# A change to a kernel

A Trainium2 kernel in raw Bass for eight cores. Each change is traced through the code before it is run; then its result is given, and at the end why.

## The inputs

The reference program's inputs, by name, type and shape, before any split over the cores:

~~~text
L0_attn_x: float32 [32, 512, 256]
L0_attn_ln_w: float32 [256]
L0_attn_ln_b: float32 [256]
L0_attn_w_xproj: float32 [256, 192]
L0_attn_w_dt: float32 [64, 256]
L0_attn_b_dt: float32 [256]
L0_attn_A_log: float32 [256, 64]
L0_attn_Dp: float32 [256]
L0_attn_w_out: float32 [256, 256]
L0_ffn_Win: float32 [256, 64]
L0_ffn_bin_: float32 [64]
L0_ffn_W1: float32 [64, 16]
L0_ffn_b1: float32 [64, 16]
L0_ffn_W2: float32 [64, 16]
L0_ffn_b2: float32 [64]
L0_ffn_Wout: float32 [64, 256]
L0_ffn_bout: float32 [256]
~~~

## The kernel

This version passes the check below. Parts that the changes do not touch are left out, as marked.

~~~python
import concourse.bass as bass
from concourse import mybir
from contextlib import ExitStack
F32 = mybir.dt.float32
BF16 = mybir.dt.bfloat16
ALU = mybir.AluOpType
ACT = mybir.ActivationFunctionType
AX = mybir.AxisListType
class Signal:
    def __init__(self, handle, per_tile, tiles):
        self.handle, self.per_tile, self.tiles = handle, per_tile, tiles
class Step:
    setup = None
    def __init__(self, r):
        self.r = r
    def of(self, signal, tile, count=None):
        per = signal.per_tile
        value = min(per * (self.r + tile) + (per if count is None else count), per * signal.tiles)
        return (signal.handle, value) if value > 0 else (self.setup.handle, 1)
def build(nc, x, per_row, x_proj, dt_proj, out_proj, bout, out, NS, M, INNER):
    TOKENS, D = x.shape
    P = 128
    H2 = D // P
    RANK = dt_proj.shape[0] - 1
    SEQ = 512
    TILES = TOKENS // P
    TC = 64
    CHUNKS = TOKENS // TC
    SEQ_TILES = SEQ // P
    G = 4
    QD = P // G
    QT = TC // G
    PARTS = 3 * H2
    TERMS = 3 * PARTS
    W = TC + 1
    UNITS = 8
    UC = P // UNITS
    NK = INNER // 2
    EPS = 1e-5
    WEIGHT_LOADS = 4
    LEAD, LAG = 3, 2
    RING = 5
    C_RING = 4
    STATS_X, NORM_X, TURN_LN, SCALE_XD, TURN_HAT, SCALE_XN = 0, 2, 4, 4, 7, 7
    PROJECT_DT_B, COPY_DT_B, PROJECT_C, COPY_C, SUM_DT, TAKE_T = 11, 11, 13, 13, 15, 15
    EXP_T, LN_U, RECIP_U, TURN_DX_FIRST, TURN_DX, DX_COPY = 0, 2, 3, 4, 8, 9
    HAT_ON_POOL = 0
    FIRST_INPUTS = (3, 3, 4, 5, 7, 9, 11, 12)
    Y_TURN, PLACE_C = 2, 3
    MIX, ADD_X = (14, 15), 14
    LAST_Y_PARTS, LAST_Y_SUM = 2, (8, 11)
    LAST_Y, LAST_MIX, LAST_TILE = 4, 6, {7: (0, 1), 8: (2, 3), 10: (4, 5)}
    TURN_X1, COPY_X1, SUM_S, COPY_S, HIDDEN = 2, 3, 5, 5, (5, 6, 7, 8)
    SUM_G, BIAS_G, SUM_F, ADD_X1 = (8, 10), 10, 12, 12
    assert H2 * NS == P and H2 * M == P and UC * TC == 1024
    ctx = ExitStack()
    with ctx:
        def sb(name, shape, dt=F32):
            return ctx.enter_context(nc.sbuf_tensor(name, shape, dt))
        def sig(name, per_tile=1):
            return Signal(ctx.enter_context(nc.semaphore(name)), per_tile, TILES)
        delta_dram = nc.dram_tensor("delta_parts", (TILES, PARTS, P * P), BF16, kind="Internal").ap()
        dx_dram = nc.dram_tensor("dx_parts", (TILES, PARTS, P * P), BF16, kind="Internal").ap()
        b_dram = nc.dram_tensor("b_parts", (TILES, PARTS, P * P), BF16, kind="Internal").ap()
        a_dram = nc.dram_tensor("a_parts", (1, PARTS, P * P), BF16, kind="Internal").ap()
        state = sb("state", [P, 2, P, W])
        decay = sb("decay", [P, 4, UC, W])
        a_rows = sb("a_rows", [P, QD, P], BF16)
        b_rows = sb("b_rows", [P, 2, QT, P], BF16)
        delta_rows = sb("delta_rows", [P, 2, G, QD // 2, TC], BF16)
        dx_rows = sb("dx_rows", [P, 2, G, QT, P], BF16)
        c_cols = sb("c_cols", [P, 2, TC, 32])
# ... lines 73 to 78 left out
        sp_ln = sb("sp_ln", [P, H2, P])
        sp_e = sb("sp_e", [P, H2, P])
        sp_u = sb("sp_u", [P, H2, P])
        sp_c = sb("sp_c", [P, H2, P])
        sp_r = sb("sp_r", [P, H2, P])
        delta_parts = sb("delta_parts_sb", [P, 3, H2, P], BF16)
        dx_parts = sb("dx_parts_sb", [P, H2, 3, P], BF16)
        b_parts = sb("b_parts_sb", [P, 3, H2, P], BF16)
        dx_tok = sb("dx_tok", [P, H2, P])
        b_tok = sb("b_tok", [P, NS])
        c_t = sb("c_t", [P, C_RING, P])
        dtr_t = sb("dtr_t", [RANK + 1, P])
        y_tok = sb("y_tok", [P, P])
        z_t = sb("z_t", [P, H2, P])
        x_res = sb("x_res", [P, D])
        x1 = sb("x1", [P, D])
        x1_ln = sb("x1_ln", [P, D])
        x1_t = sb("x1_t", [P, H2, P])
        s_t = sb("s_t", [P, P])
        hidden = sb("hidden", [P, NK, P])
        g_t = sb("g_t", [P, P])
        y_out = sb("y_out", [P, D])
        stats = sb("stats", [P, 3, 6])
        moments = sb("moments", [P, 3, 2])
        rstd = sb("rstd", [P, 3, 2])
        wdt_sb = sb("wdt_sb", [RANK + 1, D])
        bout_sb = sb("bout_sb", [P, D])
        ident = sb("ident", [P, P])
        w2_diag = sb("w2_diag", [P, NK, M])
        g_bias = sb("g_bias", [P, 1])
        def parts_of(packed, shapes):
            views, at = [], 0
            for a, b in shapes:
                views.append(packed[:, at:at + a * b].rearrange("p (a b) -> p a b", a=a))
                at += a * b
            assert at == packed.shape[1]
            return views
        per_row_sb = sb("per_row_sb", list(per_row.shape))
        A_log_sb, by_half, by_pair, b1w2, b2_bin = parts_of(
            per_row_sb, ((H2, NS), (3, H2), (3, NK), (2, INNER), (1, 2)))
        x_proj_sb = sb("x_proj_sb", list(x_proj.shape))
        wx_sb, wc_sb = parts_of(x_proj_sb, ((H2, RANK + NS), (H2, P)))
        out_proj_sb = sb("out_proj_sb", list(out_proj.shape))
        wout_sb, win_sb, fout_sb = parts_of(out_proj_sb, ((H2, D), (H2, P), (1, D)))
        minus_half = sb("minus_half", [P, 1])
        def ps(name, shape):
            return ctx.enter_context(nc.psum_tensor(name, shape, F32))
        exponent_ps = ps("exponent_ps", [P, 1024])
        input_ps = ps("input_ps", [P, 1024])
        y_ps = ps("y_ps", [P, 512])
        tr_ps = ps("tr_ps", [P, 512])
        proj_ps = ps("proj_ps", [P, 512])
        post_ps = ps("post_ps", [P, 512])
        (per_row_loaded, weights_loaded, ident_zeroed, ident_made, rows_zeroed, a_rows_zeroed, c_zeroed,
         setup_dve, setup_act, setup_done, a_split, a_written, a_loaded, ffn_setup, diag_made, ffn_ready) = (
            sig(name, 0) for name in (
                "per_row_loaded", "weights_loaded", "ident_zeroed", "ident_made", "rows_zeroed", "a_rows_zeroed",
                "c_zeroed", "setup_dve", "setup_act", "setup_done", "a_split", "a_written", "a_loaded", "ffn_setup",
                "diag_made", "ffn_ready"))
        exponent_filled = sig("exponent_filled", 16)
        decay_made = sig("decay_made", 16)
        input_filled = sig("input_filled", 16)
        input_placed = sig("input_placed", 16)
        scanned = sig("scanned", 16)
        carried = sig("carried", 4)
        c_placed = sig("c_placed", 4)
        y_summed = sig("y_summed", 2)
        y_copied = sig("y_copied", 2)
        y_turned = sig("y_turned", 2)
        z_made = sig("z_made", 2)
        b_written = sig("b_written", 64)
        delta_written = sig("delta_written", 32)
        dx_written = sig("dx_written", 64)
        delta_loaded = [sig(f"delta_loaded{h}", 128) for h in range(2)]
        rows_loaded = [sig(f"rows_loaded{k}", 128) for k in range(2)]
        x_loaded = sig("x_loaded", 16)
        normed = sig("normed", 5)
# ... lines 156 to 162 left out
        t_taken = sig("t_taken", 2)
        e_made = sig("e_made")
        ln_made = sig("ln_made")
        r_made = sig("r_made")
        softplus_steps = sig("softplus_steps", 7)
        delta_split = sig("delta_split", 5)
        dx_turned = sig("dx_turned")
        dx_copied = sig("dx_copied")
        dx_split = sig("dx_split", 5)
        b_split = sig("b_split", 6)
        res_loaded = sig("res_loaded", 16)
        mixed = sig("mixed")
        x1_steps = sig("x1_steps", 3)
        x1_normed = sig("x1_normed", 3)
        x1_biased = sig("x1_biased")
        x1_turned = sig("x1_turned")
        x1_copied = sig("x1_copied")
        s_summed = sig("s_summed")
        hidden_steps = sig("hidden_steps", 1 + NK)
        g_summed = sig("g_summed")
        g_made = sig("g_made")
        f_summed = sig("f_summed")
        out_made = sig("out_made")
        out_stored = sig("out_stored", 16)
        def is_tile(j):
            return 0 <= j < TILES
        def is_chunk(c):
            return 0 <= c < CHUNKS
        def slot_before(st, k, s):
            if s > 0:
                return st, k, s - 1
            return (st, 0, UNITS - 1) if k else (Step(st.r - 1), 1, UNITS - 1)
        def first_chunk(st, k):
            return 2 * st.r + k + 1 == 0
        def first_input_ps(s):
            return exponent_ps if s % 2 == 0 else input_ps
        def last_chunk(st, k):
            return 2 * st.r + k == CHUNKS - 1
        def exponent_of(st, k, s):
            return input_ps if last_chunk(st, k) and s % 2 else exponent_ps
        def first_units(st, slot):
            return [u for u in range(UNITS) if st.r == -1 and FIRST_INPUTS[u] == slot]
        def y_slot(st, k, after):
            return UNITS * k + after if st.r < TILES or k == 0 else LAST_Y + after // 2
        def mix_slot(st, h):
            return MIX[h] if st.r < TILES else LAST_MIX
        def add_x_slot(st):
            return ADD_X if st.r < TILES else LAST_MIX
        def post_of(st, tile):
            return post_ps if st.r + tile < TILES - 1 else input_ps[:, 512:]
        def x1_of(st, tile):
            return x1 if st.r + tile < TILES - 1 else x_in
        def run_finish(finish, st, slot):
            if st.r > TILES and slot in sum(LAST_TILE.values(), ()):
                return
            finish(st, slot)
            for s in LAST_TILE.get(slot, ()) if st.r == TILES else ():
                finish(Step(TILES + 1), s)
        def run_steps(step):
            for i in range(-LEAD, TILES + LAG):
                step(Step(i))
        def every_part_thrice(dram):
            return dram.unsqueeze(1).broadcast_to([PARTS, 3, dram.shape[1]])
        def all_parts_thrice(dram):
            return dram.unsqueeze(0).broadcast_to([3, PARTS, dram.shape[1]])
        def token_group(dram, g):
            return dram[:, g * 2 * QT * P:(g + 1) * 2 * QT * P].rearrange("r (q c) -> q r c", c=P)
        def normalise(eng, st, n, src, dst, signal, tile):
            eng.wait_ge(*st.of(signal, tile, 2))
            eng.tensor_scalar(dst[:, :], src[:, :], moments[:, n, 0:1], rstd[:, n, 1:2],
                              ALU.subtract, ALU.mult).then_inc(signal.handle, 1)
        OLD = LEAD - 1
        def softplus_u(eng, st):
            eng.wait_ge(*st.of(e_made, OLD))
            eng.tensor_scalar(sp_u[:, :, :], sp_e[:, :, :], 1.0, None, ALU.add).then_inc(softplus_steps.handle, 1)
        def softplus_rest_of_u(eng, st):
            eng.wait_ge(*st.of(softplus_steps, OLD, 1))
            eng.tensor_scalar(sp_c[:, :, :], sp_u[:, :, :], -1.0, None, ALU.add).then_inc(softplus_steps.handle, 1)
            eng.wait_ge(*st.of(softplus_steps, OLD, 2))
            eng.tensor_tensor(sp_c[:, :, :], sp_c[:, :, :], sp_e[:, :, :], ALU.subtract)\
               .then_inc(softplus_steps.handle, 1)
        def softplus_sum(eng, st):
            eng.wait_ge(*st.of(r_made, OLD))
            eng.wait_ge(*st.of(softplus_steps, OLD, 3))
            eng.tensor_tensor(sp_c[:, :, :], sp_c[:, :, :], sp_r[:, :, :], ALU.mult).then_inc(softplus_steps.handle, 1)
            eng.wait_ge(*st.of(softplus_steps, OLD, 4))
            eng.tensor_tensor(sp_c[:, :, :], sp_ln[:, :, :], sp_c[:, :, :], ALU.subtract)\
               .then_inc(softplus_steps.handle, 1)
            eng.wait_ge(*st.of(softplus_steps, OLD, 5))
            eng.tensor_tensor(sp_t[:, :, :], sp_t[:, :, :], sp_c[:, :, :], ALU.add).then_inc(softplus_steps.handle, 1)
            eng.wait_ge(*st.of(softplus_steps, OLD, 6))
            eng.tensor_tensor(sp_e[:, :, :], sp_t[:, :, :], xn_t[:, :, :], ALU.mult).then_inc(softplus_steps.handle, 1)
        def split(eng, st, rest, parts, signal):
            for a in range(3):
                if a:
                    eng.wait_ge(*st.of(signal, OLD, 2 * a))
                eng.tensor_copy(parts[a], rest).then_inc(signal.handle, 1)
                if a < 2:
                    eng.wait_ge(*st.of(signal, OLD, 2 * a + 1))
                    eng.tensor_tensor(rest, rest, parts[a], ALU.subtract).then_inc(signal.handle, 1)
        def split_delta(eng, st):
            eng.wait_ge(*st.of(softplus_steps, OLD))
            eng.wait_ge(*st.of(delta_written, OLD - 1))
            split(eng, st, sp_t[:, :, :], [delta_parts[:, a, :, :] for a in range(3)], delta_split)
        def split_b(eng, st, copies=None):
            eng.wait_ge(*st.of(proj_copied, OLD, copies))
            eng.wait_ge(*st.of(b_written, OLD - 1))
            split(eng, st, b_tok[:, :], [b_parts[:, a, 0, 0:NS] for a in range(3)], b_split)
            eng.wait_ge(*st.of(b_split, OLD, 5))
            eng.tensor_copy(b_parts[:, :, 1, NS:2 * NS], b_parts[:, :, 0, 0:NS]).then_inc(b_split.handle, 1)
        def split_dx(eng, st):
            eng.wait_ge(*st.of(dx_copied, OLD))
            eng.wait_ge(*st.of(dx_written, OLD - 1))
            split(eng, st, dx_tok[:, :, :], [dx_parts[:, :, a, :] for a in range(3)], dx_split)
        Step.setup = setup_done
        block = ctx.enter_context(nc.Block())
        @block.sync
        def _(sp):
# ... lines 281 to 286 left out
            def load_a():
                sp.wait_ge(a_split.handle, 1)
                for h in range(H2):
                    sp.dma_start(a_dram[:, 3 * h:3 * h + 3, :].rearrange("o a (p c) -> p (o a) c", c=P),
                                 b_parts[:, :, h, :]).then_inc(a_written.handle, 16)
                sp.wait_ge(a_written.handle, 16 * H2)
                sp.wait_ge(a_rows_zeroed.handle, 1)
                for g in range(G):
                    sp.dma_start(a_rows[32 * g:32 * g + TERMS, :, :].rearrange("p q c -> p (q c)"),
                                 all_parts_thrice(a_dram[0, :, g * QD * P:(g + 1) * QD * P])
                                 ).then_inc(a_loaded.handle, 16)
            def load_delta(st, k, half):
                if not is_chunk(2 * st.r + k):
                    return
                sp.wait_ge(*st.of(exponent_filled, 0, 8 * (k - 1) + 4 * (half + 1)))
                for g in range(G):
                    lo = k * P * TC + (g * QD + half * (QD // 2)) * TC
                    sp.dma_start(delta_rows[32 * g:32 * g + TERMS, half, g, :, :].rearrange("p q t -> p (q t)"),
                                 every_part_thrice(delta_dram[st.r, :, lo:lo + QD // 2 * TC])
                                 ).then_inc(delta_loaded[half].handle, 16)
            def load_b(st, k):
                if not is_chunk(2 * st.r + 2 + k):
                    return
                sp.wait_ge(*st.of(b_written, 1))
                sp.wait_ge(*st.of(input_filled, 0, 8 * k + 8))
                for g in range(G):
                    lo = (2 * g + k) * QT * P
                    sp.dma_start(b_rows[32 * g:32 * g + TERMS, k, :, :].rearrange("p q c -> p (q c)"),
                                 every_part_thrice(b_dram[st.r + 1, :, lo:lo + QT * P])
                                 ).then_inc(rows_loaded[k].handle, 16)
            def load_dx(st, k):
                if not is_chunk(2 * st.r + 2 + k):
                    return
                sp.wait_ge(*st.of(dx_written, 1))
                sp.wait_ge(*st.of(input_filled, 0, 8 * k + 8))
                for g in range(G):
                    lo = (2 * g + k) * QT * P
                    sp.dma_start(dx_rows[32 * g:32 * g + TERMS, k, g, :, :].rearrange("p q c -> p (q c)"),
                                 all_parts_thrice(dx_dram[st.r + 1, :, lo:lo + QT * P])
                                 ).then_inc(rows_loaded[k].handle, 16)
            def write_b(st):
                sp.wait_ge(*st.of(b_split, 2))
                for g in range(G):
                    sp.dma_start(token_group(b_dram[st.r + 2], g),
                                 b_parts[g:P:G, :, :, :].rearrange("p a h c -> p (a h) c")
                                 ).then_inc(b_written.handle, 16)
            def write_delta(st):
                sp.wait_ge(*st.of(delta_split, 2))
                for k in range(2):
                    sp.dma_start(
                        delta_dram[st.r + 2, :, k * P * TC:(k + 1) * P * TC].rearrange("r (p t) -> p r t", t=TC),
                        delta_parts[:, :, :, k * TC:(k + 1) * TC].rearrange("p a h t -> p (a h) t")
                    ).then_inc(delta_written.handle, 16)
            def write_dx(st):
                sp.wait_ge(*st.of(dx_split, 2))
                for g in range(G):
                    sp.dma_start(token_group(dx_dram[st.r + 2], g),
                                 dx_parts[g:P:G, :, :, :].rearrange("p h a c -> p (h a) c")
                                 ).then_inc(dx_written.handle, 16)
            def load_x(tile):
                sp.dma_start(x_in[:, :], x[tile * P:(tile + 1) * P, :]).then_inc(x_loaded.handle, 16)
            def step(st):
                r = st.r
                first = r == -1
                load_delta(st, 1, 0)
                if first:
                    sp.wait_ge(rows_zeroed.handle, 1)
                else:
                    load_b(st, 0)
                load_dx(st, 0)
                if first:
                    sp.wait_ge(*st.of(delta_written, 1))
                    for half in range(2):
                        load_delta(Step(0), 0, half)
                load_delta(st, 1, 1)
                if is_tile(r + LEAD + 1):
                    sp.wait_ge(*st.of(normed, LEAD, 3))
                    load_x(r + LEAD + 1)
                if r == -LEAD:
                    load_a()
                    write_b(Step(-2))
                if is_tile(r - 1):
                    sp.wait_ge(*st.of(x1_steps, -2, 1))
                    sp.dma_start(x_res[:, :], x[(r - 1) * P:r * P, :]).then_inc(res_loaded.handle, 16)
                load_b(st, 1)
                load_dx(st, 1)
                if is_tile(r - 2):
                    sp.wait_ge(*st.of(out_made, -2))
                    sp.dma_start(out[(r - 2) * P:(r - 1) * P, :], y_out[:, :]).then_inc(out_stored.handle, 16)
                if not first:
                    sp.wait_ge(*st.of(delta_written, 1))
                    load_delta(Step(r + 1), 0, 0)
                if r == -2:
                    load_b(Step(-1), 0)
                    write_dx(st)
                    write_delta(st)
                elif is_tile(r + 2):
                    write_b(st)
                    write_delta(st)
                    write_dx(st)
                if not first:
                    load_delta(Step(r + 1), 0, 1)
# ... lines 389 to 392 left out
        def _(pe):
            mm = pe.matmul
            pe.wait_ge(setup_done.handle, 1)
            pe.wait_ge(weights_loaded.handle, 16 * WEIGHT_LOADS)
            def exponent(st, k, s):
# ... lines 398 to 408 left out
            def scan_input(st, k, s):
                kn = (k + 1) % 2
                filled = first_input_ps(s) if first_chunk(st, k) else input_ps
                pe.wait_ge(*st.of(input_placed, 0, 8 * (k + 1) + s - (1 if first_chunk(st, k) else 0)))
                if s == 0:
                    pe.wait_ge(*st.of(rows_loaded[kn], k))
                for n in range(2):
                    q = 2 * s + n
                    last = mm(filled[:, n * 512:(n + 1) * 512], b_rows[:, kn, q, :],
                              dx_rows[:, kn, :, q, :], start=True, stop=True)
                last.then_inc(input_filled.handle, 1)
            def last_y_sum(st, part):
                units, channels = UNITS // LAST_Y_PARTS, P // LAST_Y_PARTS
                ch = slice(part * channels, (part + 1) * channels)
                pe.wait_ge(*st.of(c_placed, 0))
                pe.wait_ge(*st.of(decay_made, 0))
                pe.wait_ge(*st.of(scanned, 0, UNITS + (part + 1) * units))
                for q in range(QT):
                    for g in range(G):
# ... lines 428 to 432 left out
            def turn_y(st, k):
                pe.wait_ge(*st.of(y_copied, 0, k - 1))
                if k == 0:
                    pe.wait_ge(*st.of(t_taken, LEAD - 1))
                else:
                    pe.wait_ge(*st.of(xn_made, LEAD))
                pe.transpose(tr_ps[:, 0:P], y_tok[:, :], ident[:, :]).then_inc(y_turned.handle, 1)
            def y_sum(st, k, s):
# ... lines 441 to 445 left out
                for n in range(2):
                    for g in range(G):
                        t = QT * g + 2 * s + n
                        last = mm(y_ps[32 * g:32 * g + 32, 0:P], c_cols[:, kp, t, :], state[:, kp, :, 1 + G * (2 * s + n) + g],
                                  start=(s == 0 and n == 0), stop=(s == UNITS - 1 and n == 1))
                if s == UNITS - 1:
                    last.then_inc(y_summed.handle, 1)
            def step(st):
                r = st.r
                if r == 0:
                    pe.wait_ge(a_loaded.handle, 16 * G)
                if r == LAG:
                    pe.wait_ge(ffn_ready.handle, 1)
                for k in range(2):
                    for s in range(UNITS):
                        if is_chunk(2 * r + k):
                            exponent(st, k, s)
                        before, kb, sb = slot_before(st, k, s)
                        if is_chunk(2 * before.r + kb - 1) and before.r < TILES:
                            y_sum(before, kb, sb)
                        for part in range(LAST_Y_PARTS):
                            if UNITS * (2 * r + k) + s == LAST_Y_SUM[part] + UNITS * (CHUNKS - 1):
                                last_y_sum(Step(TILES - 1), part)
                        if is_chunk(2 * before.r + kb + 1) and not first_chunk(before, kb):
                            scan_input(before, kb, sb)
                        for c in range(2):
                            if UNITS * k + s == y_slot(st, c, Y_TURN) and is_chunk(2 * r + c - 2):
                                turn_y(st, c)
                        for unit in first_units(st, UNITS * k + s):
                            scan_input(st, 1, unit)
                        prepare(st, UNITS * k + s)
                        run_finish(finish, st, UNITS * k + s)
            def prepare(st, slot):
                r = st.r
                if slot == TURN_LN and is_tile(r + LEAD):
                    pe.wait_ge(*st.of(normed, LEAD, 3))
                    pe.wait_ge(*st.of(z_made, 0, -1))
# ... lines 483 to 485 left out
                    last.then_inc(x_turned.handle, 1)
                if slot == TURN_HAT and is_tile(r + LEAD):
                    pe.wait_ge(*st.of(hat_steps, LEAD))
                    pe.wait_ge(*st.of(xn_made, LEAD, 2))
# ... lines 490 to 492 left out
                    last.then_inc(x_turned.handle, 1)
                if slot == PROJECT_DT_B and is_tile(r + LEAD):
                    pe.wait_ge(*st.of(xn_made, LEAD))
                    pe.wait_ge(*st.of(dx_copied, LEAD - 1))
                    for h in range(H2):
                        last = mm(proj_ps[0:RANK, 0:P], wx_sb[:, h, 0:RANK], xn_t[:, h, :],
                                  start=(h == 0), stop=(h == H2 - 1))
                    for h in range(H2):
                        last = mm(proj_ps[:, P:P + NS], xn_t[:, h, :], wx_sb[:, h, RANK:RANK + NS],
                                  start=(h == 0), stop=(h == H2 - 1))
                    last.then_inc(projected.handle, 1)
                if slot == PROJECT_C and is_tile(r + LEAD):
                    pe.wait_ge(*st.of(proj_copied, LEAD, 2))
                    for h in range(H2):
                        last = mm(proj_ps[:, 2 * P:3 * P], wc_sb[:, h, :], xn_t[:, h, :],
                                  start=(h == 0), stop=(h == H2 - 1))
                    last.then_inc(projected.handle, 1)
                if slot == SUM_DT and is_tile(r + LEAD):
                    pe.wait_ge(*st.of(proj_copied, LEAD, 1))
                    pe.wait_ge(*st.of(z_made, 0, 0))
                    for h in range(H2):
                        last = mm(tr_ps[:, h * P:(h + 1) * P], wdt_sb[:, h * P:(h + 1) * P], dtr_t[:, :],
                                  start=True, stop=True)
                    last.then_inc(dt_summed.handle, 1)
                if is_tile(r + LEAD - 1) and slot == (TURN_DX_FIRST if r + LEAD - 1 == 0 else TURN_DX):
                    pe.wait_ge(*st.of(softplus_steps, LEAD - 1))
                    pe.wait_ge(*st.of(proj_copied, LEAD - 1))
# ... lines 520 to 522 left out
            def finish(st, slot):
                r = st.r
                for h in range(H2):
                    if slot == mix_slot(st, h) and is_tile(r - 1):
                        pe.wait_ge(*st.of(z_made, -1))
                        if r < TILES:
                            pe.wait_ge(*st.of(out_made, -2))
                        else:
                            pe.wait_ge(*st.of(decay_made, -1))
                        last = mm(post_of(st, -1)[:, 0:D], z_t[:, h, :], wout_sb[:, h, :],
                                  start=(h == 0), stop=(h == H2 - 1))
                        if h == H2 - 1:
                            last.then_inc(mixed.handle, 1)
                if not is_tile(r - 2):
                    return
                post = post_of(st, -2)
                if slot == TURN_X1:
                    pe.wait_ge(*st.of(x1_normed, -2))
                    for h in range(H2):
                        last = pe.transpose(post[:, h * P:(h + 1) * P], x1_ln[:, h * P:(h + 1) * P], ident[:, :])
                    last.then_inc(x1_turned.handle, 1)
                if slot == SUM_S:
                    pe.wait_ge(*st.of(x1_copied, -2))
                    for h in range(H2):
                        last = mm(post[:, 0:P], win_sb[:, h, :], x1_t[:, h, :], start=(h == 0), stop=(h == H2 - 1))
                    last.then_inc(s_summed.handle, 1)
                if slot in SUM_G:
                    part = NK // len(SUM_G)
                    at = SUM_G.index(slot) * part
                    pe.wait_ge(*st.of(hidden_steps, -2, 1 + at + part))
                    for n in range(at, at + part):
                        half = n % 2
                        last = mm(post[half * M:(half + 1) * M, 0:P], w2_diag[:, n, :], hidden[:, n, :],
                                  start=(n < 2), stop=(n >= NK - 2))
                    if slot == SUM_G[-1]:
                        last.then_inc(g_summed.handle, 1)
                if slot == SUM_F:
                    pe.wait_ge(*st.of(g_made, -2))
                    mm(post[:, 0:D], g_t[:, :], fout_sb[:, 0, :], start=True, stop=True).then_inc(f_summed.handle, 1)
            run_steps(step)
        @block.scalar
        def _(act):
            act.preload_act_table_set("natural_log_exp_and_others")
            act.wait_ge(per_row_loaded.handle, 16)
            act.activation(sp_e[:, :, 0:NS], A_log_sb, ACT.Exp).then_inc(setup_act.handle, 1)
            act.wait_ge(setup_done.handle, 1)
            def place_input(st, k, s, filled):
                act.wait_ge(*st.of(input_filled, 0, 8 * (k + 1) + s + 1))
                if s == UNITS - 1:
                    act.wait_ge(*st.of(carried, 0, 2 * k + 2))
                act.activation(state[:, (k + 1) % 2, :, 1 + 2 * G * s:1 + 2 * G * (s + 1)],
                               filled[:, :].rearrange("p (t d) -> p d t", t=2 * G),
                               ACT.Copy).then_inc(input_placed.handle, 1)
            def step(st):
                r = st.r
                for k in range(2):
                    for s in range(UNITS):
                        if is_chunk(2 * r + k):
                            act.wait_ge(*st.of(exponent_filled, 0, 8 * k + s + 1))
                            act.wait_ge(*st.of(scanned, 0, 8 * k + s + 1 - 4))
                            act.activation(decay[:, s % 4, :, 1:W],
                                           exponent_of(st, k, s)[:, :].rearrange("p (d t) -> p d t", t=TC),
                                           ACT.Exp).then_inc(decay_made.handle, 1)
                        before, kb, sb = slot_before(st, k, s)
                        if is_chunk(2 * before.r + kb + 1) and not first_chunk(before, kb):
                            place_input(before, kb, sb, input_ps)
                        slot = UNITS * k + s
                        for unit in first_units(st, slot):
                            place_input(st, 1, unit, first_input_ps(unit))
                        if slot == TAKE_T and is_tile(r + LEAD):
                            act.wait_ge(*st.of(dt_summed, LEAD))
                            act.wait_ge(*st.of(delta_split, LEAD - 1))
                            for to, f in ((sp_ln, ACT.Abs), (sp_t, ACT.Relu)):
                                act.activation(to[:, :, :], tr_ps[:, 0:D].rearrange("p (h t) -> p h t", h=H2), f)\
                                   .then_inc(t_taken.handle, 1)
                        if slot == EXP_T and is_tile(r + LEAD - 1):
                            act.wait_ge(*st.of(t_taken, LEAD - 1))
                            act.wait_ge(*st.of(dx_turned, LEAD - 2))
                            act.activation(sp_e[:, :, :], sp_ln[:, :, :], ACT.Exp, scale=-1.0)\
                               .then_inc(e_made.handle, 1)
                        if slot == LN_U and is_tile(r + LEAD - 1):
                            act.wait_ge(*st.of(softplus_steps, LEAD - 1, 1))
                            act.activation(sp_ln[:, :, :], sp_u[:, :, :], ACT.Ln).then_inc(ln_made.handle, 1)
                        if slot == RECIP_U and is_tile(r + LEAD - 1):
                            act.wait_ge(*st.of(ln_made, LEAD - 1))
                            act.activation(sp_r[:, :, :], sp_ln[:, :, :], ACT.Exp, scale=-1.0)\
                               .then_inc(r_made.handle, 1)
            run_steps(step)
        @block.vector
        def _(dve):
            def made(signal):
                count = [0]
                def then(op):
                    count[0] += 1
                    op.then_inc(signal.handle, 1)
                    dve.wait_ge(signal.handle, count[0])
                return then
            then = made(setup_dve)
            dve.memset(b_parts[:, :, :, :].rearrange("p a h c -> p (a h c)").bitcast(F32), 0.0)
            dve.memset(dtr_t[RANK:RANK + 1, :], 1.0)
            dve.memset(g_bias[M:P, :], 0.0)
            then(dve.memset(minus_half[:, :], -0.5))
            dve.memset(a_rows[:, :, :].rearrange("p q c -> p (q c)").bitcast(F32), 0.0)\
               .then_inc(a_rows_zeroed.handle, 1)
            dve.wait_ge(ident_made.handle, 1)
            dve.engine_nop().then_inc(setup_done.handle, 1)
            def split_a():
                dve.wait_ge(setup_act.handle, 1)
                rest = sp_e[:, :, 0:NS]
                then(dve.tensor_scalar(rest, rest, -1.0, None, ALU.mult))
                for a in range(3):
                    for h in range(H2):
                        part = b_parts[:, a, h, h * NS:(h + 1) * NS]
                        then(dve.tensor_copy(part, sp_e[:, h, 0:NS]))
                        if a < 2:
                            then(dve.tensor_tensor(sp_e[:, h, 0:NS], sp_e[:, h, 0:NS], part, ALU.subtract))
                dve.engine_nop().then_inc(a_split.handle, 1)
            def ffn_constants():
                then = made(ffn_setup)
                then(dve.tensor_scalar(by_pair[:, 1, :], by_pair[:, 1, :], -1.0, None, ALU.mult))
                then(dve.tensor_tensor(b1w2[0:M, 0, :], b1w2[0:M, 0, :], b1w2[0:M, 1, :], ALU.mult))
                then(dve.reduce_sum(g_bias[0:M, :], b1w2[0:M, 0, :], axis=AX.X))
                then(dve.tensor_tensor(g_bias[0:M, :], g_bias[0:M, :], b2_bin[0:M, 0, 0:1], ALU.add))
            def step(st):
                r = st.r
                for k in range(2):
                    for s in range(UNITS):
                        for c in range(2):
                            if UNITS * k + s == y_slot(st, c, 0) and is_chunk(2 * r + c - 2):
                                copy_y(st, c)
                        if is_chunk(2 * r + k):
                            dve.wait_ge(*st.of(decay_made, 0, 8 * k + s + 1))
                            if s == 0:
                                dve.wait_ge(*st.of(input_placed, 0, 8 * k + 8))
                            if s % 4 == 0:
                                dve.wait_ge(*st.of(carried, 0, 2 * k + 1 + s // 4))
                            stretch = state[:, k, UC * s:UC * (s + 1), :].rearrange("p d t -> p (d t)")
                            dve.tensor_tensor_scan(stretch, decay[:, s % 4, :, :].rearrange("p d t -> p (d t)"),
                                                   stretch, 0.0, ALU.mult, ALU.add).then_inc(scanned.handle, 1)
                        for c in range(2):
                            if UNITS * k + s == y_slot(st, c, Y_TURN + 1) and is_chunk(2 * r + c - 2):
                                make_z(st, c)
                        if s == PLACE_C:
                            place_c(st, k)
                        prepare(st, UNITS * k + s)
                        run_finish(finish, st, UNITS * k + s)
                if r == -1:
                    ffn_constants()
                    dve.wait_ge(c_zeroed.handle, 1)
            def copy_y(st, k):
                dve.wait_ge(*st.of(y_summed, 0, k - 1))
                dve.wait_ge(*st.of(y_turned, 0, k - 2))
                sums = y_ps if 2 * st.r + k - 2 < CHUNKS - 1 else input_ps
                dve.tensor_copy(y_tok[:, :].rearrange("p (g q) -> p g q", g=G),
                                sums[:, 0:P].rearrange("p (q g) -> p g q", g=G)).then_inc(y_copied.handle, 1)
            def make_z(st, k):
                dve.wait_ge(*st.of(y_turned, 0, k - 1))
                dve.wait_ge(*st.of(mixed, -2))
                tokens = slice(k * TC, (k + 1) * TC)
                dve.tensor_tensor(z_t[:, :, tokens].rearrange("p h (q g) -> p h q g", g=G),
                                  tr_ps[:, 0:P].rearrange("p (g q h) -> p h q g", g=G, h=H2),
                                  xd_t[:, (st.r - 1) % RING, :, tokens].rearrange("p h (q g) -> p h q g", g=G),
                                  ALU.add).then_inc(z_made.handle, 1)
            def place_c(st, k):
                if not is_chunk(2 * st.r + k):
                    return
                dve.wait_ge(*st.of(y_summed, 0, k - 1))
                dve.wait_ge(*st.of(proj_copied, 0))
                for h in range(H2):
                    rows = slice(h * NS, (h + 1) * NS)
                    dst = c_cols[rows, k, :, :].rearrange("p (g q) c -> p g (q c)", g=G)
                    dve.tensor_copy(dst[:, :, h:h + 34 * (QT - 1) + 1:34],
                                    c_t[rows, st.r % C_RING, k * TC:(k + 1) * TC]
                                    .rearrange("p (q g) -> p g q", g=G)).then_inc(c_placed.handle, 1)
            def prepare(st, slot):
# ... lines 698 to 701 left out
                if r == -LEAD and slot == NORM_X + 1:
                    split_a()
                if r < 0 and is_tile(r + OLD):
                    if slot == LN_U - 1:
                        softplus_u(dve, st)
                        softplus_rest_of_u(dve, st)
                    if slot == RECIP_U:
                        softplus_sum(dve, st)
                if is_tile(r + OLD) and slot == (TURN_DX_FIRST + 1 if r + OLD == 0 else DX_COPY):
                    dve.wait_ge(*st.of(dx_turned, OLD))
                    dve.wait_ge(*st.of(dx_split, OLD - 1))
# ... lines 713 to 715 left out
                    if r + OLD == 0:
                        split_dx(dve, st)
                        split_delta(dve, st)
                if not is_tile(r + LEAD):
                    return
                if slot == STATS_X:
# ... lines 722 to 725 left out
                if slot == NORM_X:
# ... lines 727 to 729 left out
                    dve.tensor_scalar(x_ln[:, :], x_in[:, :], moments[:, 0, 0:1], rstd[:, 0, 1:2],
                                      ALU.subtract, ALU.mult).then_inc(normed.handle, 1)
                    dve.wait_ge(*st.of(normed, LEAD, 3))
                    dve.bn_stats(stats[:, 1, :], x_ln[:, :]).then_inc(normed.handle, 1)
                    dve.wait_ge(*st.of(normed, LEAD, 4))
                    dve.bn_aggr(moments[:, 1, :], stats[:, 1, :]).then_inc(normed.handle, 1)
                if slot == SCALE_XD:
                    dve.wait_ge(*st.of(x_turned, LEAD, 1))
                    for h in range(H2):
                        dve.tensor_scalar(xd_t[:, (r + LEAD) % RING, h, :], tr_ps[:, h * P:(h + 1) * P],
                                          by_half[:, 2, h:h + 1], None, ALU.mult).then_inc(xn_made.handle, 1)
                if slot == SCALE_XN:
                    dve.wait_ge(*st.of(x_turned, LEAD))
                    dve.wait_ge(*st.of(softplus_steps, LEAD - 1))
                    for h in range(H2):
                        dve.tensor_scalar(xn_t[:, h, :], tr_ps[:, (2 + h) * P:(3 + h) * P],
                                          by_half[:, 0, h:h + 1], by_half[:, 1, h:h + 1],
                                          ALU.mult, ALU.add).then_inc(xn_made.handle, 1)
                if slot == COPY_DT_B:
                    dve.wait_ge(*st.of(projected, LEAD, 1))
# ... lines 750 to 752 left out
                    if r + LEAD == 0:
                        dve.wait_ge(a_written.handle, 16 * H2)
                        split_b(dve, Step(-OLD), 2)
                if slot == COPY_C:
# ... lines 757 to 759 left out
            def finish(st, slot):
                r = st.r
                if slot == add_x_slot(st) and is_tile(r - 1):
                    dve.wait_ge(*st.of(mixed, -1))
                    dve.wait_ge(*st.of(res_loaded, -1))
                    dve.tensor_tensor(x1_of(st, -1)[:, :], post_of(st, -1)[:, 0:D], x_res[:, :], ALU.add)\
                       .then_inc(x1_steps.handle, 1)
                    dve.wait_ge(*st.of(x1_steps, -1, 1))
                    dve.bn_stats(stats[:, 2, :], x1_of(st, -1)[:, :]).then_inc(x1_steps.handle, 1)
                    dve.wait_ge(*st.of(x1_steps, -1, 2))
                    dve.bn_aggr(moments[:, 2, :], stats[:, 2, :]).then_inc(x1_steps.handle, 1)
                if not is_tile(r - 2):
                    return
                post, x1_tile = post_of(st, -2), x1_of(st, -2)
                if slot == 0 and r >= TILES:
                    normalise(dve, st, 2, x1_tile, x1_ln, x1_normed, -2)
                if slot == COPY_X1:
                    dve.wait_ge(*st.of(x1_turned, -2))
                    dve.tensor_copy(x1_t[:, :, :], post[:, 0:D].rearrange("p (h t) -> p h t", h=H2))\
                       .then_inc(x1_copied.handle, 1)
                if slot == COPY_S:
                    dve.wait_ge(*st.of(s_summed, -2))
                    dve.tensor_scalar(s_t[:, :], post[:, 0:P], b2_bin[:, 0, 1:2], None, ALU.add)\
                       .then_inc(hidden_steps.handle, 1)
                if slot in HIDDEN:
                    part = NK // len(HIDDEN)
                    at = HIDDEN.index(slot) * part
                    dve.wait_ge(*st.of(hidden_steps, -2, 1 + at))
                    for n in range(at, at + part):
                        dve.tensor_scalar(hidden[:, n, :], s_t[:, :], by_pair[:, 0, n:n + 1],
                                          by_pair[:, 1, n:n + 1], ALU.mult, ALU.max).then_inc(hidden_steps.handle, 1)
                if slot == BIAS_G:
                    dve.wait_ge(*st.of(g_summed, -2))
                    dve.tensor_scalar(g_t[:, :], post[:, 0:P], g_bias[:, 0:1], None, ALU.add)\
                       .then_inc(g_made.handle, 1)
                if slot == ADD_X1:
                    dve.wait_ge(*st.of(f_summed, -2))
                    dve.wait_ge(*st.of(x1_biased, -2))
                    dve.wait_ge(*st.of(out_stored, -3))
                    dve.tensor_tensor(y_out[:, :], post[:, 0:D], x1_tile[:, :], ALU.add).then_inc(out_made.handle, 1)
            run_steps(step)
        @block.gpsimd
        def _(pool):
            pool.memset(ident[:, :], 0.0).then_inc(ident_zeroed.handle, 1)
            pool.wait_ge(ident_zeroed.handle, 1)
            pool.affine_select(out=ident[:, :], in_=ident[:, :], compare_op=ALU.not_equal, fill=1.0, base=0,
                               pattern=[[-1, P]], channel_multiplier=1).then_inc(ident_made.handle, 1)
            for half in range(2):
                pool.memset(state[:, 0, 64 * half:64 * (half + 1), 0], 0.0).then_inc(carried.handle, 1)
            pool.memset(decay[:, :, :, 0], 0.0)
            pool.memset(b_rows[:, :, :, :].rearrange("p k q c -> p (k q c)").bitcast(F32), 0.0)
            pool.wait_ge(setup_done.handle, 1)
            def carry(st, k, half):
                c = 2 * st.r + k
                if not (is_chunk(c) and is_chunk(c + 1)):
                    return
                ch = slice(64 * half, 64 * (half + 1))
                pool.wait_ge(*st.of(scanned, 0, 8 * k + 4 * (half + 1)))
                dst = state[:, (k + 1) % 2, ch, 0]
                if k == 1 and st.r % SEQ_TILES == SEQ_TILES - 1:
# ... lines 820 to 822 left out
            def rstd_of(st, n, signal, tile):
                pool.tensor_scalar(rstd[:, n, 0:1], moments[:, n, 1:2], EPS, None, ALU.add).then_inc(signal.handle, 1)
                pool.wait_ge(*st.of(signal, tile, 1))
                pool.tensor_tensor(rstd[:, n, 1:2], rstd[:, n, 0:1], minus_half[:, :], ALU.pow)\
                    .then_inc(signal.handle, 1)
            def w2_diagonals():
                last = w2_diag[:, NK - 1, :]
                pool.tensor_tensor(last, ident[:, 0:M], ident[:, M:2 * M], ALU.add).then_inc(diag_made.handle, 1)
                pool.wait_ge(diag_made.handle, 1)
                for n in range(NK):
                    op = pool.tensor_scalar(w2_diag[:, n, :], last, by_pair[:, 2, n:n + 1], None, ALU.mult)
                op.then_inc(ffn_ready.handle, 1)
            def zero_rows():
                for z in (delta_rows[:, :, :, :, :].rearrange("p k g q t -> p (k g q t)").bitcast(F32),
                          dx_rows[:, :, :, :, :].rearrange("p k g q c -> p (k g q c)").bitcast(F32)):
                    last = pool.memset(z, 0.0)
                last.then_inc(rows_zeroed.handle, 1)
            def step(st):
                r = st.r
                new = is_tile(r + LEAD)
                old = is_tile(r + LEAD - 1) and r + LEAD - 1 > 0
                if is_tile(r - 2):
                    pool.wait_ge(*st.of(x1_steps, -2))
                    pool.wait_ge(*st.of(x1_turned, -3))
                    rstd_of(st, 2, x1_normed, -2)
                    if r < TILES:
                        normalise(pool, st, 2, x1, x1_ln, x1_normed, -2)
                if old and r >= 0:
                    softplus_u(pool, st)
                if new:
                    pool.wait_ge(*st.of(normed, LEAD, 2))
                    rstd_of(st, 0, rstd_made, LEAD)
                if old and r >= 0:
                    softplus_rest_of_u(pool, st)
                if new:
                    pool.wait_ge(*st.of(normed, LEAD))
                    rstd_of(st, 1, hat_steps, LEAD)
                    if r >= HAT_ON_POOL:
                        pool.wait_ge(*st.of(x_turned, LEAD - 1))
                        normalise(pool, st, 1, x_ln, x_hat, hat_steps, LEAD)
                if r == -LEAD:
                    zero_rows()
                if r == -LEAD + 1:
                    pool.memset(c_cols[:, :, :, :], 0.0).then_inc(c_zeroed.handle, 1)
                    w2_diagonals()
                if old and r >= 0:
                    softplus_sum(pool, st)
                carry(st, 0, 0)
                if old:
                    split_b(pool, st)
                    split_delta(pool, st)
                carry(st, 0, 1)
                if is_tile(r - 2):
                    pool.wait_ge(*st.of(x1_normed, -2))
                    x1_tile = x1_of(st, -2)
                    pool.tensor_tensor(x1_tile[:, :], x1_tile[:, :], bout_sb[:, :], ALU.add)\
                        .then_inc(x1_biased.handle, 1)
                if old:
                    split_dx(pool, st)
                carry(st, 1, 0)
                carry(st, 1, 1)
            run_steps(step)
def kernel(L0_attn_x, L0_attn_ln_w, L0_attn_ln_b, L0_attn_w_xproj, L0_attn_w_dt, L0_attn_b_dt, L0_attn_A_log,
# ... lines 886 to 890 left out
    def halves(v):
        return np.asarray(v).reshape(2, 128).T
    def inner_pairs(v):
        m, inner = v.shape
        return np.asarray(v).reshape(m, inner // 2, 2).transpose(2, 0, 1)
# ... lines 896 to 898 left out
    (D, NS), (M, INNER), RANK = A_log.shape, W2.shape, np.asarray(L0_attn_w_dt).shape[0]
    def by_rows(w):
        w = np.asarray(w)
        return w.reshape(2, 128, -1).transpose(1, 0, 2).reshape(128, -1)
    def twice(w):
        return np.concatenate([w, w])
    def doubled(w):
        w = np.asarray(w).reshape(2, 128, 1, -1).transpose(1, 0, 2, 3)
        return np.concatenate([w, w], axis=2).reshape(128, -1)
# ... lines 908 to 926 left out
    args = [nc.dram_tensor(name, v.shape, mybir.dt.from_np(v.dtype), kind="ExternalInput").ap()
            for name, v in inputs[0].items()]
    args.append(nc.dram_tensor("out", x_cores[0].shape, F32, kind="ExternalOutput").ap())
# ... lines 930 to 933 left out
~~~

## The check

Each version is built for the chip and then run in the instruction-level simulator with its race detector on. The run must end, and the outputs must be finite and agree with the reference within bounds. A version can fail by a data race, a semaphore race, a deadlock, NaN or inf, wrong values, a read of memory that it has not written, or a refusal by the build. The simulator fills memory that was never written with NaN and refuses most reads of bytes that still belong to an earlier tile.

## Change 1, to the kernel above

~~~diff
--- before.py
+++ after.py
@@ -50,8 +50,8 @@
     MIX, ADD_X = (14, 15), 14
     LAST_Y_PARTS, LAST_Y_SUM = 2, (8, 11)
     LAST_Y, LAST_MIX, LAST_TILE = 4, 6, {7: (0, 1), 8: (2, 3), 10: (4, 5)}
-    TURN_X1, COPY_X1, SUM_S, COPY_S, HIDDEN = 2, 3, 5, 5, (5, 6, 7, 8)
-    SUM_G, BIAS_G, SUM_F, ADD_X1 = (8, 10), 10, 12, 12
+    TURN_X1, COPY_X1, SUM_S, HIDDEN = 2, 3, 5, (5, 6, 7, 8)
+    SUM_G, BIAS_G, SUM_F, ADD_X1 = (9, 10), 10, 12, 12
     assert H2 * NS == P and H2 * M == P and UC * TC == 1024
     ctx = ExitStack()
     with ctx:
@@ -94,7 +94,6 @@
         x1 = sb("x1", [P, D])
         x1_ln = sb("x1_ln", [P, D])
         x1_t = sb("x1_t", [P, H2, P])
-        s_t = sb("s_t", [P, P])
         hidden = sb("hidden", [P, NK, P])
         g_t = sb("g_t", [P, P])
         y_out = sb("y_out", [P, D])
@@ -106,6 +105,7 @@
         ident = sb("ident", [P, P])
         w2_diag = sb("w2_diag", [P, NK, M])
         g_bias = sb("g_bias", [P, 1])
+        hidden_bias = sb("hidden_bias", [P, NK])
         def parts_of(packed, shapes):
             views, at = [], 0
             for a, b in shapes:
@@ -130,11 +130,12 @@
         proj_ps = ps("proj_ps", [P, 512])
         post_ps = ps("post_ps", [P, 512])
         (per_row_loaded, weights_loaded, ident_zeroed, ident_made, rows_zeroed, a_rows_zeroed, c_zeroed,
-         setup_dve, setup_act, setup_done, a_split, a_written, a_loaded, ffn_setup, diag_made, ffn_ready) = (
+         setup_dve, setup_act, setup_done, a_split, a_written, a_loaded, ffn_setup, ffn_biased, diag_made,
+         ffn_ready) = (
             sig(name, 0) for name in (
                 "per_row_loaded", "weights_loaded", "ident_zeroed", "ident_made", "rows_zeroed", "a_rows_zeroed",
                 "c_zeroed", "setup_dve", "setup_act", "setup_done", "a_split", "a_written", "a_loaded", "ffn_setup",
-                "diag_made", "ffn_ready"))
+                "ffn_biased", "diag_made", "ffn_ready"))
         exponent_filled = sig("exponent_filled", 16)
         decay_made = sig("decay_made", 16)
         input_filled = sig("input_filled", 16)
@@ -178,7 +179,7 @@
         x1_turned = sig("x1_turned")
         x1_copied = sig("x1_copied")
         s_summed = sig("s_summed")
-        hidden_steps = sig("hidden_steps", 1 + NK)
+        hidden_made = sig("hidden_made", NK)
         g_summed = sig("g_summed")
         g_made = sig("g_made")
         f_summed = sig("f_summed")
@@ -549,10 +550,10 @@
                 if slot in SUM_G:
                     part = NK // len(SUM_G)
                     at = SUM_G.index(slot) * part
-                    pe.wait_ge(*st.of(hidden_steps, -2, 1 + at + part))
+                    pe.wait_ge(*st.of(hidden_made, -2))
                     for n in range(at, at + part):
                         half = n % 2
-                        last = mm(post[half * M:(half + 1) * M, 0:P], w2_diag[:, n, :], hidden[:, n, :],
+                        last = mm(post[half * M:(half + 1) * M, 2 * P:3 * P], w2_diag[:, n, :], hidden[:, n, :],
                                   start=(n < 2), stop=(n >= NK - 2))
                     if slot == SUM_G[-1]:
                         last.then_inc(g_summed.handle, 1)
@@ -607,6 +608,18 @@
                             act.wait_ge(*st.of(ln_made, LEAD - 1))
                             act.activation(sp_r[:, :, :], sp_ln[:, :, :], ACT.Exp, scale=-1.0)\
                                .then_inc(r_made.handle, 1)
+                        run_finish(hidden_units, st, slot)
+            def hidden_units(st, slot):
+                if not is_tile(st.r - 2) or slot not in HIDDEN:
+                    return
+                part = NK // len(HIDDEN)
+                at = HIDDEN.index(slot) * part
+                act.wait_ge(ffn_biased.handle, 1)
+                act.wait_ge(*st.of(s_summed, -2))
+                act.wait_ge(*st.of(g_summed, -3))
+                for n in range(at, at + part):
+                    act.activation(hidden[:, n, :], post_of(st, -2)[:, 0:P], ACT.Relu, bias=hidden_bias[:, n:n + 1],
+                                   scale=by_pair[:, 0, n:n + 1]).then_inc(hidden_made.handle, 1)
             run_steps(step)
         @block.vector
         def _(dve):
@@ -639,10 +652,10 @@
                 dve.engine_nop().then_inc(a_split.handle, 1)
             def ffn_constants():
                 then = made(ffn_setup)
-                then(dve.tensor_scalar(by_pair[:, 1, :], by_pair[:, 1, :], -1.0, None, ALU.mult))
-                then(dve.tensor_tensor(b1w2[0:M, 0, :], b1w2[0:M, 0, :], b1w2[0:M, 1, :], ALU.mult))
-                then(dve.reduce_sum(g_bias[0:M, :], b1w2[0:M, 0, :], axis=AX.X))
-                then(dve.tensor_tensor(g_bias[0:M, :], g_bias[0:M, :], b2_bin[0:M, 0, 0:1], ALU.add))
+                then(dve.tensor_scalar(hidden_bias[:, :], by_pair[:, 0, :], b2_bin[:, 0, 1:2], None, ALU.mult))
+                then(dve.tensor_tensor(hidden_bias[:, :], hidden_bias[:, :], by_pair[:, 1, :], ALU.add))
+                then(dve.tensor_copy(g_bias[0:M, :], b2_bin[0:M, 0, 0:1]))
+                dve.engine_nop().then_inc(ffn_biased.handle, 1)
             def step(st):
                 r = st.r
                 for k in range(2):
@@ -777,20 +790,9 @@
                     dve.wait_ge(*st.of(x1_turned, -2))
                     dve.tensor_copy(x1_t[:, :, :], post[:, 0:D].rearrange("p (h t) -> p h t", h=H2))\
                        .then_inc(x1_copied.handle, 1)
-                if slot == COPY_S:
-                    dve.wait_ge(*st.of(s_summed, -2))
-                    dve.tensor_scalar(s_t[:, :], post[:, 0:P], b2_bin[:, 0, 1:2], None, ALU.add)\
-                       .then_inc(hidden_steps.handle, 1)
-                if slot in HIDDEN:
-                    part = NK // len(HIDDEN)
-                    at = HIDDEN.index(slot) * part
-                    dve.wait_ge(*st.of(hidden_steps, -2, 1 + at))
-                    for n in range(at, at + part):
-                        dve.tensor_scalar(hidden[:, n, :], s_t[:, :], by_pair[:, 0, n:n + 1],
-                                          by_pair[:, 1, n:n + 1], ALU.mult, ALU.max).then_inc(hidden_steps.handle, 1)
                 if slot == BIAS_G:
                     dve.wait_ge(*st.of(g_summed, -2))
-                    dve.tensor_scalar(g_t[:, :], post[:, 0:P], g_bias[:, 0:1], None, ALU.add)\
+                    dve.tensor_scalar(g_t[:, :], post[:, 2 * P:3 * P], g_bias[:, 0:1], None, ALU.add)\
                        .then_inc(g_made.handle, 1)
                 if slot == ADD_X1:
                     dve.wait_ge(*st.of(f_summed, -2))
~~~

### Trace

1. Hunks in order.
- Constants: `COPY_S` goes; `SUM_G` moves from (8, 10) to (9, 10).
- Buffers: `s_t` [P, P] goes; `hidden_bias` [P, NK] arrives.
- Semaphores: `ffn_biased` is new; `hidden_steps` (1 + NK per tile) becomes `hidden_made` (NK per tile).
- PE, `SUM_G`: waits for the tile's whole `hidden_made`; output moves to `post` columns `2 * P:3 * P`.
- ACT: `hidden_units` writes `hidden` from `post[:, 0:P]`.
- DVE, `ffn_constants`: makes `hidden_bias`, copies `g_bias`, raises `ffn_biased`.
- DVE, `finish`: the `COPY_S` and `HIDDEN` blocks go; `BIAS_G` reads columns `2 * P:3 * P`.

2. Arithmetic. Is the value the same? The old code formed s = post + b_in, then max(w1·s, −b1), and put Σ b1·w2 + b2 into `g_bias`. Since relu(w1·s + b1) = max(w1·s, −b1) + b1, that sum restored the missing b1. The new code computes relu(w1·post + (w1·b_in + b1)) and keeps only b2 in `g_bias[0:M]`. `by_pair[:, 1, :]` is no longer negated, and its new use adds it with positive sign. `g_bias[M:P, :]` is still zeroed at setup, so b2 enters only one half. The results agree up to rounding.

3. Setup order. Who writes `hidden_bias` before ACT reads it? The first `then(...)` writes w1·b_in and waits on `ffn_setup` 1; the second adds b1 in place and waits for 2; the copy to `g_bias` waits for 3. Only then does `dve.engine_nop().then_inc(ffn_biased.handle, 1)` run. The increment therefore follows waits on completed writes and does not rely on an unordered nop. It happens at the end of step -1, while ACT first waits for `ffn_biased` in step 2. The packed input was loaded before: `split_a` waits for `setup_act`, which ACT raises after `per_row_loaded`. ACT's own read of `by_pair[:, 0, ...]` follows its own wait of 16 on that semaphore.

4. Operand legality. The input is F32 PSUM, the output F32 SBUF, and scale and bias are [P, 1] slices. The Trainium skill's ScalarE page gives `out = func(scale * in + bias)` with scale and bias allowed as per-partition pointers, and reads PSUM on that engine. Is a table missing? The same page lists relu as filler in every set, and ACT already uses `ACT.Relu` under the preloaded set. The DVE scalar `b2_bin[:, 0, 1:2]` is [P, 1], and `by_pair[:, 0, :]` matches `hidden_bias` at [P, NK]. SBUF gains NK·4 bytes per partition and loses 512; growth is not a concern.

5. A middle trip, step r (tile r-2), for deadlock. ACT at slot 5 first makes `decay` unit 5 and places the previous unit, then waits for `s_summed` value r-1. PE raises it at its slot 5 after `x1_copied`, made by DVE at slot 3 after `x1_turned` from PE slot 2. The chain behind that is Pool's `x1_normed`, which stands on `x1_steps` of the previous step. DVE's scans through slot 3 need decays 0 to 3, already issued by ACT. PE's `TURN_LN` at slot 4 needs `z_made` from DVE slot 3 and `normed` from slot 2. Pool's earlier work needs `e_made` and `r_made`, from ACT slots 0 and 3. Nothing printed points back to ACT work behind its slot-5 wait. The waits inside `exponent` and parts of `y_sum` are left out; the slot walk uses only the printed lines.

6. Does PE wait at slot 9 for something ACT cannot reach? `st.of(hidden_made, -2)` is NK·(r-1). With `part = NK // 4`, ACT's slots 5, 6, 7, 8 issue n = 0 through NK-1. ACT's slot 8 needs `exponent_filled` 9 and the chunk-boundary placement; PE issues its printed `scan_input` at slot 8, before slot 9. `carried` in that placement is 4r + 2, from the previous step's carries. So the target can be reached. `g_summed` then follows at PE slot 10, `BIAS_G` on DVE at slot 10, and `SUM_F` at 12.

7. PSUM bank. ACT reads `post` columns 0:128 over slots 5 to 8. Can PE or DVE be in the same bank? Before it, DVE's `COPY_X1` finished, because PE waited `x1_copied` before `SUM_S`. PE's next write to that bank is `SUM_G`, which waits for all NK ACT completions. DVE's next read waits `g_summed`. The `MIX` writes of slots 14 and 15 wait `out_made` for tile r-2, which is after `f_summed`. The lost DVE waits on `s_summed` are covered through `g_summed`. No overlapping pair remains.

8. Accumulation bits. `start=(n < 2)` starts one group at partitions 0:M and another at M:2M; M = P / H2, with `H2 = 2` seen from the two-half layouts, so M = 64. The PSUM page says the clear covers the bank on the quadrants written, and groups in different quadrants are independent. Quadrants 0–1 and 2–3 are disjoint. Clearing leaves the `SUM_S` data in place, and nothing accumulates on it. `SUM_F` writes 0:D = 0:256 with `start=True`, apart from 256:384. Column 384 is within the 512 of `post`.

9. Reuse of `hidden`. ACT waits `st.of(g_summed, -3)` before writing. At r = 2 this value is 0, so `of` returns `setup_done` ≥ 1. At r = 3 it is 1, the end of tile 0's PE reads. PE completes matmuls in order, as the TensorE page states, so that last increment covers slot 9's matmuls too.

10. Last tile. In step TILES, `LAST_TILE` runs slots 4 and 5 of step TILES+1 at slot 10. PE first finishes `SUM_G` of tile TILES-2 and raises `g_summed` to TILES-1, then does the last `SUM_S`. ACT there runs `hidden_units` with slot 5 and waits for exactly those two values. DVE copied `x1_t` at its slot 8. In step TILES+1, `run_finish` skips slots 0 to 5, and slots 6, 7, 8 supply the other three quarters; PE's slots 9 and 10 follow.

11. Does the last tile's other bank collide? `post_of` gives `input_ps[:, 512:]`, whose columns 256:384 are in range. `copy_y` reads `input_ps[:, 0:P]` for the last chunk, in the other bank. The mix into the upper bank waits for `decay_made` of tile TILES-1, after ACT's last exponential there, and ACT's hidden reads follow `s_summed`. That closes the bank question here.

12. Weighing. No fault appears in formula, order, bank use or counts. The riskiest new access is ACT's repeated read of `post[:, 0:P]`, beside PE's writes into the same bank. It is closed by `pe.wait_ge(*st.of(hidden_made, -2))` ahead of `SUM_G`, with `s_summed` on the other side. The `g_summed` wait closes the reuse of `hidden`. The version is expected to pass; some unseen lines leave a small doubt.

Verdict before the run: it passes the check (chance of passing: 92 in 100).

### Result

The version passed the check. It also gave the right result on a Trainium2 chip.

## Why change 1 passed

A near version failed with a data race:

~~~text
PsumBankConflict: PSUM bank conflict (core 0): PE WRITE(post_ps) and the earlier Activation READ(post_ps) both use PSUM bank 7, partitions 0-31, and nothing orders them: the earlier instruction is Activation instruction #119 and engine PE is only synchronized with Activation instructions through #117.
Prior Instruction I-6652 : ACT Activation out=[dt.float32@hidden_set+640:[[1024, 128], [1, 128]]] in=[dt.float32@post_ps_set:[[512, 128], [1, 128]], dt.float32@hidden_bias_set+5:[[8, 128], [1, 1]], dt.float32@per_row_sb_set+139:[[192, 128], [1, 1]], 0] func=ActivationFunctionType.Relu  update:S[hidden_made]++1
[cut]
~~~

From that version to this one:

~~~diff
--- before.py
+++ after.py
@@ -52,5 +52,5 @@
     LAST_Y, LAST_MIX, LAST_TILE = 4, 6, {7: (0, 1), 8: (2, 3), 10: (4, 5)}
     TURN_X1, COPY_X1, SUM_S, HIDDEN = 2, 3, 5, (5, 6, 7, 8)
-    SUM_G, BIAS_G, SUM_F, ADD_X1 = (8, 10), 10, 12, 12
+    SUM_G, BIAS_G, SUM_F, ADD_X1 = (9, 10), 10, 12, 12
     assert H2 * NS == P and H2 * M == P and UC * TC == 1024
     ctx = ExitStack()
@@ -551,5 +551,5 @@
                     part = NK // len(SUM_G)
                     at = SUM_G.index(slot) * part
-                    pe.wait_ge(*st.of(hidden_made, -2, at + part))
+                    pe.wait_ge(*st.of(hidden_made, -2))
                     for n in range(at, at + part):
                         half = n % 2
~~~

The case rests on PSUM bank separation. ACT reads `post_of(st, -2)[:, 0:P]` through its hidden units, while PE writes `2 * P:3 * P` of the same bank. Disjoint columns do not help: the PSUM skill page says any two engines meeting in one bank and quadrant collide, and the message applies that rule.

The near version shows the weak form. With `NK` = 8 (the message's `hidden_bias` row stride), PE's first part has `at` = 0 and `part` = 4, so `at + part` asked for four units of the tile. That protects the four `hidden` slices those matmuls read, but ACT still had units 4 to 7 to read from the bank. The message names a unit past the count: `hidden_set+640` is 640/128 = unit 5, and `hidden_bias_set+5` agrees. PE was synchronized with ACT through #117 and the read is #119.

Here `pe.wait_ge(*st.of(hidden_made, -2))` asks for 8(r-2) + 8 = 8(r-1), so all eight reads are complete before the first write. On the other side `s_summed` holds ACT until `SUM_S` is done. DVE's reads of the bank on either side are closed by `x1_copied` and `g_summed`, and the next tile's mix into `post_ps` waits for `out_made`. The version passed on the simulator and on a chip; no chip run of the near version is shown.

The trace in hindsight. Step 7 decided it: PE's next write into the bank waits for all `NK` ACT completions. Step 12 names ACT's reads beside PE's writes as the riskiest access and that same wait as what closes it, and the near version failed exactly there. The recounts hold: `hidden_made` 8(r-1), `carried` 4r + 2, `g_summed` 0 at r = 2 and 1 at r = 3, and the last tile's `g_summed` TILES-1. Step 5 leaned on left-out lines of `exponent` and `y_sum` for the absence of a cycle, and said so; the run settles that doubt.

To carry over. When elementwise work reading a PSUM tile moves to another engine and a matmul writes other columns of that bank, check that the matmul waits for every remaining read of the bank in its quadrants, not just for the slices it consumes.
